# A change to a kernel

A Trainium2 kernel in Tile for eight cores. Each change is traced through the code before it is run; then its result is given, and at the end why.

## The inputs

From the reference program:

~~~python
kernel_name = 'mk_prb_d1_jaxref_r4_b4c94a'
~~~

The reference program's inputs, by name, type and shape, before any split over the cores:

~~~text
L0_attn_x: bfloat16 [4, 2048, 256]
L0_attn_Wq: bfloat16 [256, 256]
L0_attn_bq: bfloat16 [256]
L0_attn_Wk: bfloat16 [256, 256]
L0_attn_bk: bfloat16 [256]
L0_attn_Wv: bfloat16 [256, 256]
L0_attn_bv: bfloat16 [256]
L0_attn_Wp: bfloat16 [256, 256]
L0_attn_bp: bfloat16 [256]
L0_attn_bias_table: bfloat16 [499, 16]
L0_attn_temperature: bfloat16 [1]
L0_ffn_w1: bfloat16 [1024, 256]
L0_ffn_b1: bfloat16 [1024]
L0_ffn_w2: bfloat16 [256, 1024]
L0_ffn_b2: bfloat16 [256]
~~~

## The kernel

This version passes the check below.

~~~python
import numpy as np
import concourse.bass as bass
import concourse.tile as tile
from concourse import mybir
FP = mybir.dt.float32
BF = mybir.dt.bfloat16
ALU = mybir.AluOpType
ACTF = mybir.ActivationFunctionType
AX = mybir.AxisListType
ET = mybir.EngineType
NTOK = 2048
EMB = 256
NH = 16
NHG = 4
NT = 16
WLEN = 768
SLOTS = 3
def input_shard_spec():
    return {"L0_attn_x": (("core_a", "core_b"), None, None)}
def kernel(tc, ins, outs):
    nc = tc.nc
    out = outs[0]
    pid = nc.partition_id()
    half = pid % 2
    ident_np = np.eye(128, dtype=np.float32)
    ident_d = nc.inline_tensor(ident_np, name="ident_c")
    flip_d = nc.inline_tensor(np.ascontiguousarray(ident_np[::-1]), name="flip_c")
    scr = nc.dram_tensor("bias_scr", [NH, WLEN], BF)
    scr2 = nc.dram_tensor("bias_scr2", [NH, 512], BF)
    from contextlib import ExitStack
    with ExitStack() as st:
        con = st.enter_context(tc.sbuf_pool(name="con", bufs=1))
        wk = st.enter_context(tc.sbuf_pool(name="wk", bufs=2))
        pp = st.enter_context(tc.sbuf_pool(name="pp", bufs=4))
        w1p = st.enter_context(tc.sbuf_pool(name="w1p", bufs=1))
        dr = st.enter_context(tc.tile_pool(name="dr", bufs=1, space=bass.MemoryType.DRAM))
        ps_s = st.enter_context(tc.psum_pool(name="ps_s", bufs=2))
        ps_a = st.enter_context(tc.psum_pool(name="ps_a", bufs=1))
        ps_m = st.enter_context(tc.psum_pool(name="ps_m", bufs=1))
        st.enter_context(tc.manual_schedule(engines={ET.Activation}))
        nc.scalar.preload_act_table_set("natural_log_exp_and_others")
        xo = con.tile([128, NT, EMB], BF, name="xo")
        xv = ins["L0_attn_x"][0].rearrange("(i two p) c -> two p i c", two=2, p=128)
        own = xv[bass.ds(half, 1)].rearrange("o p i c -> (o p) i c")
        oth = xv[bass.ds(1 - half, 1)].rearrange("o p i c -> (o p) i c")
        nc.sync.dma_start(out=xo[:, 0:2], in_=own[:, 0:2])
        nc.sync.dma_start(out=xo[:, 2:4], in_=own[:, 2:4])
        wraw = {}
        def load_w(nm):
            t = con.tile([128, 2, EMB], BF, name="raw" + nm)
            nc.scalar.dma_start(out=t[:], in_=ins["L0_attn_" + nm].rearrange("(k p) c -> p k c", p=128))
            wraw[nm] = t
        load_w("Wk")
        load_w("Wq")
        identf = con.tile([128, 128], FP, name="identf")
        nc.scalar.dma_start(out=identf[:], in_=ident_d[:, :])
        brow = con.tile([1, 3, NH, 32], BF, name="brow")
        nc.vector.memset(brow[:], 0.0)
        nc.vector.memset(brow[:, 1, :, 16:17], 1.0)
        tmp1 = con.tile([128, 1], BF, name="tmp1")
        nc.scalar.dma_start(out=tmp1[:], in_=ins["L0_attn_temperature"][:].partition_broadcast(128))
        with nc.allow_non_contiguous_dma(reason="padded bias rows"):
            for k, nm in enumerate(("bq", "bk", "bv")):
                nc.scalar.dma_start(out=brow[:, k, :, 0:16], in_=ins["L0_attn_" + nm].rearrange("(o h d) -> o h d", o=1, d=16))
        nc.sync.dma_start(out=xo[:, 4:8], in_=own[:, 4:8])
        load_w("Wv")
        nc.sync.dma_start(out=xo[:, 8:12], in_=oth[:, 0:4])
        nc.sync.dma_start(out=xo[:, 12:16], in_=oth[:, 4:8])
        wpad = {}
        for nm in ("Wk", "Wq"):
            t = con.tile([128, 2, NH, 32], BF, name="pad" + nm)
            nc.gpsimd.memset(t[:], 0.0)
            wpad[nm] = t
        ident = con.tile([128, 128], BF, name="ident")
        nc.vector.tensor_copy(ident[:], identf[:])
        epsb = con.tile([128, 1], FP, name="epsb")
        nc.vector.memset(epsb[:], 1e-5)
        one1 = con.tile([1, 1], BF, name="one1")
        nc.vector.memset(one1[:], 1.0)
        vt = con.tile([128, NT, NH, 32], BF, name="vt")
        for c in range(4):
            nc.gpsimd.memset(vt[:, 4 * c:4 * c + 4, :, 16:32], 1.0)
        flipf = con.tile([128, 128], FP, name="flipf")
        flip = con.tile([128, 128], BF, name="flip")
        tab = con.tile([128, 4, NH], BF, name="tab")
        nc.gpsimd.memset(tab[:], 0.0)
        wp_pad = con.tile([128, NHG, EMB], BF, name="wp_pad")
        nc.gpsimd.memset(wp_pad[:], 0.0)
        w1n = con.tile([128, 8, EMB], BF, name="w1n")
        w2n = con.tile([128, 2, 1024], BF, name="w2n")
        bpb = con.tile([128, EMB], BF, name="bpb")
        b2b = con.tile([128, EMB], BF, name="b2b")
        b1b = con.tile([128, 8], BF, name="b1b")
        def late_loads():
            nc.sync.dma_start(out=flipf[:], in_=flip_d[:, :])
            tv = ins["L0_attn_bias_table"]
            nc.sync.dma_start(out=tab[:, 0:3, :], in_=tv[0:384, :].rearrange("(k p) h -> p k h", p=128))
            nc.sync.dma_start(out=tab[0:115, 3, :], in_=tv[384:499, :])
            nc.vector.tensor_copy(flip[:], flipf[:])
        def later_loads():
            nc.sync.dma_start(out=w1n[:], in_=ins["L0_ffn_w1"].rearrange("(t p) c -> p t c", p=128))
            nc.sync.dma_start(out=w2n[:], in_=ins["L0_ffn_w2"].rearrange("(t p) c -> p t c", p=128))
            wpv = ins["L0_attn_Wp"].rearrange("(g j d) c -> j d g c", j=4, d=16)
            for j in range(4):
                nc.sync.dma_start(out=wp_pad[32 * j:32 * j + 16, :, :], in_=wpv[j])
            nc.sync.dma_start(out=bpb[:], in_=ins["L0_attn_bp"][:].partition_broadcast(128))
            nc.sync.dma_start(out=b2b[:], in_=ins["L0_ffn_b2"][:].partition_broadcast(128))
            with nc.allow_non_contiguous_dma(reason="tiny"):
                nc.sync.dma_start(out=b1b[:], in_=ins["L0_ffn_b1"].rearrange("(t p) -> p t", p=128))
        late_loads()
        sc = con.tile([128, 1], FP, name="sc")
        bqk = con.tile([128, 3, NHG], FP, name="bqk")
        bv_b = con.tile([128, NHG], BF, name="bv_b")
        def small_consts():
            nc.vector.tensor_scalar(sc[:], tmp1[:], 0.1, 10.0, op0=ALU.max, op1=ALU.min)
            nc.vector.reciprocal(sc[:], sc[:])
            nc.vector.tensor_scalar_mul(sc[:], sc[:], 1.0 / 16.0)
            for nm in ("Wk", "Wq"):
                nc.scalar.copy(wpad[nm][:, :, :, 0:16], wraw[nm][:].rearrange("p k (h d) -> p k h d", d=16))
            pbias = ps_m.tile([128, 3, NHG], FP, name="M")
            for k in range(3):
                for g in range(NHG):
                    nc.tensor.matmul(pbias[:, k, g:g + 1], brow[:, k, 4 * g:4 * g + 4, :].rearrange("o h d -> o (h d)"), one1[:], start=True, stop=True)
            nc.vector.tensor_copy(bqk[:], pbias[:])
            nc.vector.tensor_copy(bv_b[:], pbias[:, 2, :])
        mv = con.tile([128, NT, 2], FP, name="mv")
        rstd = con.tile([128, NT], FP, name="rstd")
        xnT = con.tile([128, 2, NTOK], BF, name="xnT")
        kT = con.tile([128, NHG, NTOK], BF, name="kT")
        qT = con.tile([128, NHG, 1024], BF, name="qT")
        def ln_stats(c):
            for i in range(4 * c, 4 * c + 4):
                bs = wk.tile([128, 6], FP, name="bs")
                nc.vector.bn_stats(bs[:], xo[:, i, :])
                nc.vector.bn_aggr(mv[:, i, :], bs[:])
            s = slice(4 * c, 4 * c + 4)
            nc.scalar.activation(rstd[:, s], mv[:, s, 1], ACTF.Ln, bias=epsb[:])
            nc.scalar.activation(rstd[:, s], rstd[:, s], ACTF.Exp, scale=-0.5)
        def ln_apply(c):
            xn = wk.tile([128, 4, EMB], BF, name="xn")
            for i in range(4 * c, 4 * c + 4):
                eng = nc.vector if c == 0 else nc.gpsimd
                eng.tensor_scalar(xn[:, i - 4 * c, :], xo[:, i, :], mv[:, i, 0:1], rstd[:, i:i + 1], op0=ALU.subtract, op1=ALU.mult)
            for k in range(2):
                pt = ps_m.tile([128, 512], BF, name="M")
                for ii in range(4):
                    nc.tensor.transpose(pt[:, 128 * ii:128 * ii + 128], xn[:, ii, 128 * k:128 * k + 128], ident[:])
                if c == 0 and k == 1:
                    nc.scalar.copy(xnT[:, k, 512 * c:512 * c + 512], pt[:])
                else:
                    nc.vector.tensor_copy(xnT[:, k, 512 * c:512 * c + 512], pt[:])
        def proj_k(c, g, pool=None):
            p = (pool or ps_m).tile([128, 512], FP, name="S" if pool is ps_s else "M")
            for k in range(2):
                nc.tensor.matmul(p[:], wpad["Wk"][:, k, 4 * g:4 * g + 4, :].rearrange("p h d -> p (h d)"), xnT[:, k, 512 * c:512 * c + 512], start=(k == 0), stop=(k == 1))
            nc.vector.tensor_scalar_add(kT[:, g, 512 * c:512 * c + 512], p[:], bqk[:, 1, g:g + 1])
        def proj_q(c, g, pool=None):
            p = (pool or ps_m).tile([128, 512], FP, name="S" if pool is ps_s else "M")
            for k in range(2):
                nc.tensor.matmul(p[:], wpad["Wq"][:, k, 4 * g:4 * g + 4, :].rearrange("p h d -> p (h d)"), xnT[:, k, 512 * c:512 * c + 512], start=(k == 0), stop=(k == 1))
            nc.vector.tensor_scalar(qT[:, g, 512 * c:512 * c + 512], p[:], bqk[:, 0, g:g + 1], sc[:], op0=ALU.add, op1=ALU.mult)
        def proj_v(i):
            p = ps_m.tile([128, EMB], FP, name="M")
            for k in range(2):
                nc.tensor.matmul(p[:], xnT[:, k, 128 * i:128 * i + 128], wraw["Wv"][:, k, :], start=(k == 0), stop=(k == 1))
            nc.vector.tensor_copy(vt[:, i, :, 0:16], p[:].rearrange("p (h d) -> p h d", d=16))
        def chunk_rest(c):
            proj_k(c, 0)
            if c == 0:
                proj_q(0, 0)
            for i in range(4 * c, 4 * c + 4):
                proj_v(i)
        ln_stats(0)
        small_consts()
        ln_apply(0)
        proj_k(0, 0, ps_s)
        proj_q(0, 0, ps_s)
        ln_stats(1)
        ln_stats(2)
        for i in range(4):
            proj_v(i)
        biasT = con.tile([128, 4, NH, 128], BF, name="biasT")
        wext = con.tile([NH, WLEN], FP, name="wext")
        whl = con.tile([NH, WLEN], BF, name="whl")
        t498 = con.tile([NH, 1], FP, name="t498")
        def bias_prep():
            pb = ps_m.tile([NH, 512], BF, name="M")
            for k in range(4):
                nc.tensor.transpose(pb[:, 128 * k:128 * k + 128], tab[:, k, :], ident[:])
            nc.gpsimd.memset(wext[:], 0.0)
            nc.vector.tensor_copy(t498[:], pb[:, 498:499])
            nc.vector.tensor_scalar(wext[:, 0:499], pb[:, 0:499], t498[:], sc[0:NH, :], op0=ALU.subtract, op1=ALU.mult)
            nc.vector.tensor_copy(whl[:], wext[:])
            nc.sync.dma_start(out=scr[:, :], in_=whl[:])
            nc.sync.dma_start(out=scr2[:, :], in_=whl[:, bass.ds(half * 256, 512)])
            sa, sb = scr[:, :], scr2[:, :]
            for blk in range(4):
                if blk < 2:
                    src = bass.AP(sa.tensor, 128 * (1 + 2 * blk), [[1, 128], [WLEN, NH], [1, 128]])
                else:
                    src = bass.AP(sb.tensor, 256 * (blk - 2), [[1, 128], [512, NH], [1, 128]])
                nc.sync.dma_start(out=biasT[:, blk], in_=src)
        KORD = [0, 1, 2, 3, 4, 5, 8, 9, 10, 11, 12, 13, 6, 7, 14, 15]
        BIAS = {(6, 0): 1, (7, 0): 0, (7, 1): 1, (14, 0): 3, (15, 0): 2, (15, 1): 3}
        alpha1 = con.tile([128, 8], FP, name="alpha1")
        b1 = con.tile([128, 8], FP, name="b1")
        w1T = con.tile([128, 2, 1024], BF, name="w1T")
        w2T = con.tile([128, 8, EMB], BF, name="w2T")
        al2 = con.tile([128, EMB], FP, name="al2")
        hT = con.tile([128, 8, 1024], BF, name="hT")
        base = con.tile([128, 8, EMB], FP, name="base")
        cb = con.tile([128, EMB], FP, name="cb")
        def ffn_prep():
            nc.vector.tensor_copy(b1[:], b1b[:])
            nc.vector.tensor_reduce(alpha1[:], w1n[:], axis=AX.X, op=ALU.add, apply_absolute_value=True)
            nc.vector.tensor_scalar_mul(alpha1[:], alpha1[:], 1.0 / EMB)
            sg = w1p.tile([128, 8, EMB], BF, name="sg")
            sl = w1p.tile([128, 8, EMB], BF, name="sl")
            nc.vector.tensor_scalar(sg[:], w1n[:], 0.0, None, op0=ALU.is_gt)
            nc.vector.tensor_scalar(sl[:], w1n[:], 0.0, None, op0=ALU.is_lt)
            nc.vector.tensor_sub(sg[:], sg[:], sl[:])
            for k in range(2):
                for q in range(2):
                    pt = ps_m.tile([128, 512], BF, name="M")
                    for t in range(4):
                        nc.tensor.transpose(pt[:, 128 * t:128 * t + 128], sg[:, 4 * q + t, 128 * k:128 * k + 128], ident[:])
                    nc.vector.tensor_copy(w1T[:, k, 512 * q:512 * q + 512], pt[:])
            w2r = w1p.tile([128, 8, EMB], BF, name="w2r")
            for q in range(4):
                pt = ps_m.tile([128, 2, EMB], BF, name="M")
                for t in range(2):
                    for d in range(2):
                        nc.tensor.transpose(pt[:, t, 128 * d:128 * d + 128], w2n[:, d, 128 * (2 * q + t):128 * (2 * q + t) + 128], ident[:])
                nc.vector.tensor_copy(w2r[:, 2 * q:2 * q + 2, :], pt[:])
            sg2 = w1p.tile([128, 8, EMB], BF, name="sg")
            sl2 = w1p.tile([128, 8, EMB], BF, name="sl")
            nc.vector.tensor_scalar(sg2[:], w2r[:], 0.0, None, op0=ALU.is_gt)
            nc.vector.tensor_scalar(sl2[:], w2r[:], 0.0, None, op0=ALU.is_lt)
            nc.vector.tensor_sub(w2T[:], sg2[:], sl2[:])
            ab = w1p.tile([128, 8, EMB], BF, name="sg")
            nc.vector.tensor_mul(ab[:], w2T[:], w2r[:])
            ones = con.tile([128, 128], BF, name="ones")
            nc.vector.memset(ones[:], 1.0 / 1024.0)
            pa = ps_m.tile([128, EMB], FP, name="M")
            for t in range(8):
                nc.tensor.matmul(pa[:], ones[:], ab[:, t, :], start=(t == 0), stop=(t == 7))
            nc.vector.tensor_copy(al2[:], pa[:])
            bvr = con.tile([128, NHG, 128], BF, name="bvr")
            nc.vector.tensor_copy(bvr[:], bv_b[:].unsqueeze(2).to_broadcast([128, NHG, 128]))
            pc = ps_m.tile([128, EMB], FP, name="M")
            for g in range(NHG):
                nc.tensor.matmul(pc[:], bvr[:, g, :], wp_pad[:, g, :], start=(g == 0), stop=(g == NHG - 1))
            nc.vector.tensor_add(cb[:], pc[:], bpb[:])
            nc.vector.tensor_add(cb[:], cb[:], b2b[:])
        def ffn_up():
            for t in range(8):
                p = ps_s.tile([128, 2, 512], FP, name="S")
                for c in range(2):
                    for k in range(2):
                        nc.tensor.matmul(p[:, c, :], w1T[:, k, 128 * t:128 * t + 128], xnT[:, k, 512 * c:512 * c + 512], start=(k == 0), stop=(k == 1))
                nc.scalar.activation(hT[:, t, :].rearrange("p (c f) -> p c f", c=2), p[:], ACTF.Gelu, bias=b1[:, t:t + 1], scale=alpha1[:, t:t + 1])
        def ffn_down():
            for i in range(8):
                p = ps_m.tile([128, EMB], FP, name="M")
                for t in range(8):
                    nc.tensor.matmul(p[:], hT[:, t, 128 * i:128 * i + 128], w2T[:, t, :], start=(t == 0), stop=(t == 7))
                xb = wk.tile([128, EMB], FP, name="xb")
                nc.gpsimd.tensor_tensor(xb[:], xo[:, i, :], cb[:], op=ALU.add)
                nc.vector.tensor_mul(base[:, i, :], p[:], al2[:])
                nc.gpsimd.tensor_tensor(base[:, i, :], base[:, i, :], xb[:], op=ALU.add)
        QB = [(0, 512), (512, 256), (768, 128), (896, 128)]
        attT = con.tile([128, NHG, 1024], BF, name="attT")
        ob = con.tile([128, 8, EMB], BF, name="ob")
        mask = [16 + (i % 16) for i in range(32)]
        units = []
        for bi, (q0, qw) in enumerate(QB):
            m = 512 // qw
            for g in range(NHG):
                for kg in range(NT // m):
                    for j in range(4):
                        units.append((bi, g, kg, j))
        state = {}
        def finish_head_group(bi, g):
            q0, qw = QB[bi]
            acc = state.pop((bi, g))
            accs = wk.tile([128, 512], FP, name="accs")
            nc.vector.tensor_copy(accs[:, 0:qw], acc[:, 0:qw])
            den = wk.tile([128, 512], FP, name="den")
            nc.vector.stream_shuffle(den[:, 0:qw], accs[:, 0:qw], mask)
            nc.vector.reciprocal(den[:, 0:qw], den[:, 0:qw])
            nc.vector.tensor_mul(attT[:, g, q0:q0 + qw], accs[:, 0:qw], den[:, 0:qw])
        def finish_block(bi):
            q0, qw = QB[bi]
            i0, n = q0 // 128, qw // 128
            for i in range(i0, i0 + n):
                p = ps_m.tile([128, EMB], FP, name="M")
                for g in range(NHG):
                    nc.tensor.matmul(p[:], attT[:, g, 128 * i:128 * i + 128], wp_pad[:, g, :], start=(g == 0), stop=(g == NHG - 1))
                nc.vector.tensor_add(ob[:, i, :], p[:], base[:, i, :])
            mine = ob[:, i0:i0 + n, :].rearrange("p i c -> p (i c)")
            every = dr.tile([128, 8, n * EMB], BF, name="every%d" % bi)
            with tc.collective(replica_groups=[list(range(8))], shared_outs=[every[:]], sems=1) as cc:
                (recv,) = cc.sems
                inc = cc.remote_dma_broadcast_einops(every[:], mine, remote_sem=recv, repeat="R p f -> S p R f")
                cc.wait_inc(recv, inc, acquire=[every[:]])
            ov = out.rearrange("b (i two p) c -> p b two i c", two=2, p=128)
            ev = every[:].rearrange("p (b two) (i c) -> p b two i c", two=2, c=EMB)
            for b in range(4):
                for t in range(2):
                    nc.sync.dma_start(out=ov[:, b, t, i0:i0 + n, :], in_=ev[:, b, t])
        def attn_tile(tu):
            S = ps_s.tile([128, SLOTS, 512], FP, name="S")
            P = pp.tile([128, SLOTS, 512], BF, name="P")
            n = len(tu)
            for z in range(4):
                for s, (bi, g, kg, j) in enumerate(tu):
                    q0, qw = QB[bi]
                    m = 512 // qw
                    if z >= m:
                        continue
                    r = slice(32 * j, 32 * j + 32)
                    kt = KORD[kg * m + z]
                    nc.tensor.matmul(S[:, s, z * qw:(z + 1) * qw], kT[r, g, 128 * kt:128 * kt + 128], qT[r, g, q0:q0 + qw], start=True, stop=True, tile_position=(32 * j, 0))
            for s, (bi, g, kg, j) in enumerate(tu):
                q0, qw = QB[bi]
                m = 512 // qw
                for z in range(m):
                    kt = KORD[kg * m + z]
                    for il in range(2):
                        if (kt, il) in BIAS and q0 <= 128 * il < q0 + qw:
                            a = z * qw + 128 * il - q0
                            nc.tensor.matmul(S[:, s, a:a + 128], flip[:], biasT[:, BIAS[(kt, il)], 4 * g + j, :], start=False, stop=True, skip_group_check=True)
            nc.scalar.activation(P[:, 0:n, :], S[:, 0:n, :], ACTF.Exp)
            for s, (bi, g, kg, j) in enumerate(tu):
                q0, qw = QB[bi]
                m = 512 // qw
                if (bi, g) not in state:
                    state[(bi, g)] = ps_a.tile([128, 512], FP, name="acc")
                acc = state[(bi, g)]
                for z in range(m):
                    kt = KORD[kg * m + z]
                    nc.tensor.matmul(acc[32 * j:32 * j + 32, 0:qw], vt[:, kt, 4 * g + j, :], P[:, s, z * qw:(z + 1) * qw], start=(kg * m + z == 0), stop=(kg * m + z == NT - 1), tile_position=(0, 32 * j))
                if kg == NT // m - 1 and j == 3:
                    finish_head_group(bi, g)
                    if g == NHG - 1:
                        finish_block(bi)
        tiles = [units[i:i + SLOTS] for i in range(0, len(units), SLOTS)]
        for ti, tu in enumerate(tiles):
            if ti == 0:
                ln_apply(1)
                chunk_rest(1)
                bias_prep()
                later_loads()
                ln_apply(2)
            if ti == 4:
                ln_stats(3)
                chunk_rest(2)
            if ti == 8:
                ln_apply(3)
                chunk_rest(3)
            if ti == 16:
                for g in range(1, NHG):
                    for c in range(4):
                        proj_k(c, g)
                    proj_q(0, g)
                for g in range(NHG):
                    proj_q(1, g)
                ffn_prep()
            if ti == 43:
                ffn_up()
                ffn_down()
            attn_tile(tu)
~~~

## The check

Each version is built for the chip and then run in the instruction-level simulator with its race detector on. The run must end, and the outputs must be finite and agree with the reference within bounds. A version can fail by a data race, a semaphore race, a deadlock, NaN or inf, wrong values, a read of memory that it has not written, or a refusal by the build. The simulator fills memory that was never written with NaN and refuses most reads of bytes that still belong to an earlier tile. Tile gives a tile its slot at its first write; tiles of one tag take their slots in the order in which the code first writes them, while other ready work may be reordered; a deadlock over slots is found when the kernel is built.

## Change 1, to the kernel above

~~~diff
--- before.py
+++ after.py
@@ -2,6 +2,7 @@
 import concourse.bass as bass
 import concourse.tile as tile
 from concourse import mybir
+from contextlib import ExitStack
 FP = mybir.dt.float32
 BF = mybir.dt.bfloat16
 ALU = mybir.AluOpType
@@ -15,6 +16,10 @@
 NT = 16
 WLEN = 768
 SLOTS = 3
+QB = [(0, 512), (512, 256), (768, 128), (896, 128)]
+KORD = [0, 1, 2, 3, 4, 5, 8, 9, 10, 11, 12, 13, 6, 7, 14, 15]
+BIAS = {(6, 0): 1, (7, 0): 0, (7, 1): 1, (14, 0): 3, (15, 0): 2, (15, 1): 3}
+GELU_AT = 41
 def input_shard_spec():
     return {"L0_attn_x": (("core_a", "core_b"), None, None)}
 def kernel(tc, ins, outs):
@@ -27,7 +32,6 @@
     flip_d = nc.inline_tensor(np.ascontiguousarray(ident_np[::-1]), name="flip_c")
     scr = nc.dram_tensor("bias_scr", [NH, WLEN], BF)
     scr2 = nc.dram_tensor("bias_scr2", [NH, 512], BF)
-    from contextlib import ExitStack
     with ExitStack() as st:
         con = st.enter_context(tc.sbuf_pool(name="con", bufs=1))
         wk = st.enter_context(tc.sbuf_pool(name="wk", bufs=2))
@@ -37,7 +41,7 @@
         ps_s = st.enter_context(tc.psum_pool(name="ps_s", bufs=2))
         ps_a = st.enter_context(tc.psum_pool(name="ps_a", bufs=1))
         ps_m = st.enter_context(tc.psum_pool(name="ps_m", bufs=1))
-        st.enter_context(tc.manual_schedule(engines={ET.Activation}))
+        st.enter_context(tc.manual_schedule(engines={ET.Activation, ET.PE, ET.DVE, ET.Pool}))
         nc.scalar.preload_act_table_set("natural_log_exp_and_others")
         xo = con.tile([128, NT, EMB], BF, name="xo")
         xv = ins["L0_attn_x"][0].rearrange("(i two p) c -> two p i c", two=2, p=128)
@@ -46,57 +50,59 @@
         nc.sync.dma_start(out=xo[:, 0:2], in_=own[:, 0:2])
         nc.sync.dma_start(out=xo[:, 2:4], in_=own[:, 2:4])
         wraw = {}
-        def load_w(nm):
+        def load_w(nm, eng):
             t = con.tile([128, 2, EMB], BF, name="raw" + nm)
-            nc.scalar.dma_start(out=t[:], in_=ins["L0_attn_" + nm].rearrange("(k p) c -> p k c", p=128))
+            eng.dma_start(out=t[:], in_=ins["L0_attn_" + nm].rearrange("(k p) c -> p k c", p=128))
             wraw[nm] = t
-        load_w("Wk")
-        load_w("Wq")
+        load_w("Wk", nc.scalar)
+        load_w("Wq", nc.scalar)
         identf = con.tile([128, 128], FP, name="identf")
         nc.scalar.dma_start(out=identf[:], in_=ident_d[:, :])
         brow = con.tile([1, 3, NH, 32], BF, name="brow")
-        nc.vector.memset(brow[:], 0.0)
-        nc.vector.memset(brow[:, 1, :, 16:17], 1.0)
+        nc.gpsimd.memset(brow[:], 0.0)
+        nc.gpsimd.memset(brow[:, 1, :, 16:17], 1.0)
         tmp1 = con.tile([128, 1], BF, name="tmp1")
-        nc.scalar.dma_start(out=tmp1[:], in_=ins["L0_attn_temperature"][:].partition_broadcast(128))
         with nc.allow_non_contiguous_dma(reason="padded bias rows"):
-            for k, nm in enumerate(("bq", "bk", "bv")):
-                nc.scalar.dma_start(out=brow[:, k, :, 0:16], in_=ins["L0_attn_" + nm].rearrange("(o h d) -> o h d", o=1, d=16))
-        nc.sync.dma_start(out=xo[:, 4:8], in_=own[:, 4:8])
-        load_w("Wv")
+            for k, nm in enumerate(("bq", "bk")):
+                nc.sync.dma_start(out=brow[:, k, :, 0:16], in_=ins["L0_attn_" + nm].rearrange("(o h d) -> o h d", o=1, d=16))
+            nc.sync.dma_start(out=tmp1[:], in_=ins["L0_attn_temperature"][:].partition_broadcast(128))
+            nc.sync.dma_start(out=xo[:, 4:8], in_=own[:, 4:8])
+            load_w("Wv", nc.sync)
+            nc.sync.dma_start(out=brow[:, 2, :, 0:16], in_=ins["L0_attn_bv"].rearrange("(o h d) -> o h d", o=1, d=16))
         nc.sync.dma_start(out=xo[:, 8:12], in_=oth[:, 0:4])
+        tab = con.tile([128, 4, NH], BF, name="tab")
+        nc.gpsimd.memset(tab[:], 0.0)
+        tv = ins["L0_attn_bias_table"]
+        nc.sync.dma_start(out=tab[:, 0:3, :], in_=tv[0:384, :].rearrange("(k p) h -> p k h", p=128))
+        nc.sync.dma_start(out=tab[0:115, 3, :], in_=tv[384:499, :])
         nc.sync.dma_start(out=xo[:, 12:16], in_=oth[:, 4:8])
+        flipf = con.tile([128, 128], FP, name="flipf")
+        nc.sync.dma_start(out=flipf[:], in_=flip_d[:, :])
         wpad = {}
         for nm in ("Wk", "Wq"):
             t = con.tile([128, 2, NH, 32], BF, name="pad" + nm)
             nc.gpsimd.memset(t[:], 0.0)
             wpad[nm] = t
-        ident = con.tile([128, 128], BF, name="ident")
-        nc.vector.tensor_copy(ident[:], identf[:])
         epsb = con.tile([128, 1], FP, name="epsb")
         nc.vector.memset(epsb[:], 1e-5)
         one1 = con.tile([1, 1], BF, name="one1")
         nc.vector.memset(one1[:], 1.0)
+        ones = con.tile([128, 128], BF, name="ones")
+        nc.vector.memset(ones[:], 1.0 / 1024.0)
         vt = con.tile([128, NT, NH, 32], BF, name="vt")
-        for c in range(4):
-            nc.gpsimd.memset(vt[:, 4 * c:4 * c + 4, :, 16:32], 1.0)
-        flipf = con.tile([128, 128], FP, name="flipf")
+        nc.gpsimd.memset(vt[:, 0:4, :, 16:32], 1.0)
         flip = con.tile([128, 128], BF, name="flip")
-        tab = con.tile([128, 4, NH], BF, name="tab")
-        nc.gpsimd.memset(tab[:], 0.0)
+        ident = con.tile([128, 128], BF, name="ident")
         wp_pad = con.tile([128, NHG, EMB], BF, name="wp_pad")
-        nc.gpsimd.memset(wp_pad[:], 0.0)
         w1n = con.tile([128, 8, EMB], BF, name="w1n")
         w2n = con.tile([128, 2, 1024], BF, name="w2n")
         bpb = con.tile([128, EMB], BF, name="bpb")
         b2b = con.tile([128, EMB], BF, name="b2b")
         b1b = con.tile([128, 8], BF, name="b1b")
-        def late_loads():
-            nc.sync.dma_start(out=flipf[:], in_=flip_d[:, :])
-            tv = ins["L0_attn_bias_table"]
-            nc.sync.dma_start(out=tab[:, 0:3, :], in_=tv[0:384, :].rearrange("(k p) h -> p k h", p=128))
-            nc.sync.dma_start(out=tab[0:115, 3, :], in_=tv[384:499, :])
-            nc.vector.tensor_copy(flip[:], flipf[:])
+        sc = con.tile([128, 1], FP, name="sc")
+        bqk = con.tile([128, 3, NHG], FP, name="bqk")
+        bqs = con.tile([128, NHG], FP, name="bqs")
+        bv_b = con.tile([128, NHG], BF, name="bv_b")
         def later_loads():
             nc.sync.dma_start(out=w1n[:], in_=ins["L0_ffn_w1"].rearrange("(t p) c -> p t c", p=128))
             nc.sync.dma_start(out=w2n[:], in_=ins["L0_ffn_w2"].rearrange("(t p) c -> p t c", p=128))
@@ -107,90 +113,65 @@
             nc.sync.dma_start(out=b2b[:], in_=ins["L0_ffn_b2"][:].partition_broadcast(128))
             with nc.allow_non_contiguous_dma(reason="tiny"):
                 nc.sync.dma_start(out=b1b[:], in_=ins["L0_ffn_b1"].rearrange("(t p) -> p t", p=128))
-        late_loads()
-        sc = con.tile([128, 1], FP, name="sc")
-        bqk = con.tile([128, 3, NHG], FP, name="bqk")
-        bv_b = con.tile([128, NHG], BF, name="bv_b")
-        def small_consts():
-            nc.vector.tensor_scalar(sc[:], tmp1[:], 0.1, 10.0, op0=ALU.max, op1=ALU.min)
-            nc.vector.reciprocal(sc[:], sc[:])
-            nc.vector.tensor_scalar_mul(sc[:], sc[:], 1.0 / 16.0)
-            for nm in ("Wk", "Wq"):
-                nc.scalar.copy(wpad[nm][:, :, :, 0:16], wraw[nm][:].rearrange("p k (h d) -> p k h d", d=16))
-            pbias = ps_m.tile([128, 3, NHG], FP, name="M")
-            for k in range(3):
-                for g in range(NHG):
-                    nc.tensor.matmul(pbias[:, k, g:g + 1], brow[:, k, 4 * g:4 * g + 4, :].rearrange("o h d -> o (h d)"), one1[:], start=True, stop=True)
-            nc.vector.tensor_copy(bqk[:], pbias[:])
-            nc.vector.tensor_copy(bv_b[:], pbias[:, 2, :])
         mv = con.tile([128, NT, 2], FP, name="mv")
         rstd = con.tile([128, NT], FP, name="rstd")
         xnT = con.tile([128, 2, NTOK], BF, name="xnT")
         kT = con.tile([128, NHG, NTOK], BF, name="kT")
         qT = con.tile([128, NHG, 1024], BF, name="qT")
-        def ln_stats(c):
-            for i in range(4 * c, 4 * c + 4):
-                bs = wk.tile([128, 6], FP, name="bs")
-                nc.vector.bn_stats(bs[:], xo[:, i, :])
-                nc.vector.bn_aggr(mv[:, i, :], bs[:])
+        xns = {}
+        def st_tile(i):
+            bs = wk.tile([128, 6], FP, name="bs")
+            nc.vector.bn_stats(bs[:], xo[:, i, :])
+            nc.vector.bn_aggr(mv[:, i, :], bs[:])
+        def ln_rstd(c):
             s = slice(4 * c, 4 * c + 4)
             nc.scalar.activation(rstd[:, s], mv[:, s, 1], ACTF.Ln, bias=epsb[:])
             nc.scalar.activation(rstd[:, s], rstd[:, s], ACTF.Exp, scale=-0.5)
         def ln_apply(c):
-            xn = wk.tile([128, 4, EMB], BF, name="xn")
-            for i in range(4 * c, 4 * c + 4):
-                eng = nc.vector if c == 0 else nc.gpsimd
-                eng.tensor_scalar(xn[:, i - 4 * c, :], xo[:, i, :], mv[:, i, 0:1], rstd[:, i:i + 1], op0=ALU.subtract, op1=ALU.mult)
+            xns[c] = wk.tile([128, 4, EMB], BF, name="xn")
+            for z in range(4):
+                i = 4 * c + z
+                eng = nc.vector if (c == 0 and z != 3) else nc.gpsimd
+                eng.tensor_scalar(xns[c][:, z, :], xo[:, i, :], mv[:, i, 0:1], rstd[:, i:i + 1], op0=ALU.subtract, op1=ALU.mult)
+        def transp(c, pool, nm, split=False):
+            pt = pool.tile([128, 2, 512], BF, name=nm)
             for k in range(2):
-                pt = ps_m.tile([128, 512], BF, name="M")
-                for ii in range(4):
-                    nc.tensor.transpose(pt[:, 128 * ii:128 * ii + 128], xn[:, ii, 128 * k:128 * k + 128], ident[:])
-                if c == 0 and k == 1:
-                    nc.scalar.copy(xnT[:, k, 512 * c:512 * c + 512], pt[:])
-                else:
-                    nc.vector.tensor_copy(xnT[:, k, 512 * c:512 * c + 512], pt[:])
-        def proj_k(c, g, pool=None):
-            p = (pool or ps_m).tile([128, 512], FP, name="S" if pool is ps_s else "M")
+                for z in range(4):
+                    nc.tensor.transpose(pt[:, k, 128 * z:128 * z + 128], xns[c][:, z, 128 * k:128 * k + 128], ident[:])
+            cs = slice(512 * c, 512 * c + 512)
+            if split:
+                nc.vector.tensor_copy(xnT[:, 0, cs], pt[:, 0, :])
+                nc.scalar.copy(xnT[:, 1, cs], pt[:, 1, :])
+            else:
+                nc.vector.tensor_copy(xnT[:, :, cs], pt[:])
+        def proj_mm(p, nm, c, g):
             for k in range(2):
-                nc.tensor.matmul(p[:], wpad["Wk"][:, k, 4 * g:4 * g + 4, :].rearrange("p h d -> p (h d)"), xnT[:, k, 512 * c:512 * c + 512], start=(k == 0), stop=(k == 1))
+                nc.tensor.matmul(p, wpad[nm][:, k, 4 * g:4 * g + 4, :].rearrange("p h d -> p (h d)"), xnT[:, k, 512 * c:512 * c + 512], start=(k == 0), stop=(k == 1))
+        def proj_k(c, g):
+            p = ps_m.tile([128, 512], FP, name="M")
+            proj_mm(p[:], "Wk", c, g)
             nc.vector.tensor_scalar_add(kT[:, g, 512 * c:512 * c + 512], p[:], bqk[:, 1, g:g + 1])
-        def proj_q(c, g, pool=None):
-            p = (pool or ps_m).tile([128, 512], FP, name="S" if pool is ps_s else "M")
-            for k in range(2):
-                nc.tensor.matmul(p[:], wpad["Wq"][:, k, 4 * g:4 * g + 4, :].rearrange("p h d -> p (h d)"), xnT[:, k, 512 * c:512 * c + 512], start=(k == 0), stop=(k == 1))
+        def proj_q(c, g):
+            p = ps_m.tile([128, 512], FP, name="M")
+            proj_mm(p[:], "Wq", c, g)
             nc.vector.tensor_scalar(qT[:, g, 512 * c:512 * c + 512], p[:], bqk[:, 0, g:g + 1], sc[:], op0=ALU.add, op1=ALU.mult)
         def proj_v(i):
-            p = ps_m.tile([128, EMB], FP, name="M")
-            for k in range(2):
-                nc.tensor.matmul(p[:], xnT[:, k, 128 * i:128 * i + 128], wraw["Wv"][:, k, :], start=(k == 0), stop=(k == 1))
-            nc.vector.tensor_copy(vt[:, i, :, 0:16], p[:].rearrange("p (h d) -> p h d", d=16))
-        def chunk_rest(c):
-            proj_k(c, 0)
-            if c == 0:
-                proj_q(0, 0)
-            for i in range(4 * c, 4 * c + 4):
-                proj_v(i)
-        ln_stats(0)
-        small_consts()
-        ln_apply(0)
-        proj_k(0, 0, ps_s)
-        proj_q(0, 0, ps_s)
-        ln_stats(1)
-        ln_stats(2)
-        for i in range(4):
-            proj_v(i)
+            p = ps_m.tile([128, 2, EMB], FP, name="M")
+            for z in range(2):
+                for k in range(2):
+                    nc.tensor.matmul(p[:, z, :], xnT[:, k, 128 * (i + z):128 * (i + z) + 128], wraw["Wv"][:, k, :], start=(k == 0), stop=(k == 1))
+            nc.vector.tensor_copy(vt[:, i:i + 2, :, 0:16], p[:].rearrange("p z (h d) -> p z h d", d=16))
         biasT = con.tile([128, 4, NH, 128], BF, name="biasT")
         wext = con.tile([NH, WLEN], FP, name="wext")
         whl = con.tile([NH, WLEN], BF, name="whl")
         t498 = con.tile([NH, 1], FP, name="t498")
         def bias_prep():
+            nc.vector.tensor_copy(flip[:], flipf[:])
             pb = ps_m.tile([NH, 512], BF, name="M")
             for k in range(4):
                 nc.tensor.transpose(pb[:, 128 * k:128 * k + 128], tab[:, k, :], ident[:])
-            nc.gpsimd.memset(wext[:], 0.0)
             nc.vector.tensor_copy(t498[:], pb[:, 498:499])
-            nc.vector.tensor_scalar(wext[:, 0:499], pb[:, 0:499], t498[:], sc[0:NH, :], op0=ALU.subtract, op1=ALU.mult)
-            nc.vector.tensor_copy(whl[:], wext[:])
+            nc.vector.tensor_scalar(whl[:, 0:499], pb[:, 0:499], t498[:], sc[0:NH, :], op0=ALU.subtract, op1=ALU.mult)
             nc.sync.dma_start(out=scr[:, :], in_=whl[:])
             nc.sync.dma_start(out=scr2[:, :], in_=whl[:, bass.ds(half * 256, 512)])
             sa, sb = scr[:, :], scr2[:, :]
@@ -200,8 +181,6 @@
                 else:
                     src = bass.AP(sb.tensor, 256 * (blk - 2), [[1, 128], [512, NH], [1, 128]])
                 nc.sync.dma_start(out=biasT[:, blk], in_=src)
-        KORD = [0, 1, 2, 3, 4, 5, 8, 9, 10, 11, 12, 13, 6, 7, 14, 15]
-        BIAS = {(6, 0): 1, (7, 0): 0, (7, 1): 1, (14, 0): 3, (15, 0): 2, (15, 1): 3}
         alpha1 = con.tile([128, 8], FP, name="alpha1")
         b1 = con.tile([128, 8], FP, name="b1")
         w1T = con.tile([128, 2, 1024], BF, name="w1T")
@@ -210,65 +189,63 @@
         hT = con.tile([128, 8, 1024], BF, name="hT")
         base = con.tile([128, 8, EMB], FP, name="base")
         cb = con.tile([128, EMB], FP, name="cb")
-        def ffn_prep():
-            nc.vector.tensor_copy(b1[:], b1b[:])
-            nc.vector.tensor_reduce(alpha1[:], w1n[:], axis=AX.X, op=ALU.add, apply_absolute_value=True)
-            nc.vector.tensor_scalar_mul(alpha1[:], alpha1[:], 1.0 / EMB)
-            sg = w1p.tile([128, 8, EMB], BF, name="sg")
-            sl = w1p.tile([128, 8, EMB], BF, name="sl")
-            nc.vector.tensor_scalar(sg[:], w1n[:], 0.0, None, op0=ALU.is_gt)
-            nc.vector.tensor_scalar(sl[:], w1n[:], 0.0, None, op0=ALU.is_lt)
-            nc.vector.tensor_sub(sg[:], sg[:], sl[:])
+        sg = w1p.tile([128, 8, EMB], BF, name="sg")
+        sl = w1p.tile([128, 8, EMB], BF, name="sl")
+        w2r = w1p.tile([128, 8, EMB], BF, name="w2r")
+        bvr = con.tile([128, NHG, 128], BF, name="bvr")
+        def f_alpha(z):
+            s = slice(2 * z, 2 * z + 2)
+            nc.vector.tensor_reduce(alpha1[:, s], w1n[:, s, :], axis=AX.X, op=ALU.add, apply_absolute_value=True)
+            if z == 3:
+                nc.vector.tensor_scalar_mul(alpha1[:], alpha1[:], 1.0 / EMB)
+                nc.vector.tensor_copy(b1[:], b1b[:])
+        def f_sign(dst, src, z):
+            s = slice(4 * z, 4 * z + 4)
+            nc.vector.tensor_scalar(sg[:, s, :], src[:, s, :], 0.0, None, op0=ALU.is_gt)
+            nc.vector.tensor_scalar(sl[:, s, :], src[:, s, :], 0.0, None, op0=ALU.is_lt)
+            nc.vector.tensor_sub(dst[:, s, :], sg[:, s, :], sl[:, s, :])
+        def f_w1t(q):
+            pt = ps_m.tile([128, 2, 512], BF, name="M")
             for k in range(2):
-                for q in range(2):
-                    pt = ps_m.tile([128, 512], BF, name="M")
-                    for t in range(4):
-                        nc.tensor.transpose(pt[:, 128 * t:128 * t + 128], sg[:, 4 * q + t, 128 * k:128 * k + 128], ident[:])
-                    nc.vector.tensor_copy(w1T[:, k, 512 * q:512 * q + 512], pt[:])
-            w2r = w1p.tile([128, 8, EMB], BF, name="w2r")
-            for q in range(4):
-                pt = ps_m.tile([128, 2, EMB], BF, name="M")
-                for t in range(2):
-                    for d in range(2):
-                        nc.tensor.transpose(pt[:, t, 128 * d:128 * d + 128], w2n[:, d, 128 * (2 * q + t):128 * (2 * q + t) + 128], ident[:])
-                nc.vector.tensor_copy(w2r[:, 2 * q:2 * q + 2, :], pt[:])
-            sg2 = w1p.tile([128, 8, EMB], BF, name="sg")
-            sl2 = w1p.tile([128, 8, EMB], BF, name="sl")
-            nc.vector.tensor_scalar(sg2[:], w2r[:], 0.0, None, op0=ALU.is_gt)
-            nc.vector.tensor_scalar(sl2[:], w2r[:], 0.0, None, op0=ALU.is_lt)
-            nc.vector.tensor_sub(w2T[:], sg2[:], sl2[:])
-            ab = w1p.tile([128, 8, EMB], BF, name="sg")
-            nc.vector.tensor_mul(ab[:], w2T[:], w2r[:])
-            ones = con.tile([128, 128], BF, name="ones")
-            nc.vector.memset(ones[:], 1.0 / 1024.0)
+                for t in range(4):
+                    nc.tensor.transpose(pt[:, k, 128 * t:128 * t + 128], sg[:, 4 * q + t, 128 * k:128 * k + 128], ident[:])
+            nc.vector.tensor_copy(w1T[:, :, 512 * q:512 * q + 512], pt[:])
+        def f_w2t(q):
+            pt = ps_m.tile([128, 4, EMB], BF, name="M")
+            for t in range(4):
+                for d in range(2):
+                    nc.tensor.transpose(pt[:, t, 128 * d:128 * d + 128], w2n[:, d, 128 * (4 * q + t):128 * (4 * q + t) + 128], ident[:])
+            nc.vector.tensor_copy(w2r[:, 4 * q:4 * q + 4, :], pt[:])
+        def f_abs(z):
+            s = slice(4 * z, 4 * z + 4)
+            nc.vector.tensor_mul(sg[:, s, :], w2T[:, s, :], w2r[:, s, :])
+        def f_al2():
             pa = ps_m.tile([128, EMB], FP, name="M")
             for t in range(8):
-                nc.tensor.matmul(pa[:], ones[:], ab[:, t, :], start=(t == 0), stop=(t == 7))
+                nc.tensor.matmul(pa[:], ones[:], sg[:, t, :], start=(t == 0), stop=(t == 7))
             nc.vector.tensor_copy(al2[:], pa[:])
-            bvr = con.tile([128, NHG, 128], BF, name="bvr")
+        def f_cb():
             nc.vector.tensor_copy(bvr[:], bv_b[:].unsqueeze(2).to_broadcast([128, NHG, 128]))
             pc = ps_m.tile([128, EMB], FP, name="M")
             for g in range(NHG):
                 nc.tensor.matmul(pc[:], bvr[:, g, :], wp_pad[:, g, :], start=(g == 0), stop=(g == NHG - 1))
             nc.vector.tensor_add(cb[:], pc[:], bpb[:])
             nc.vector.tensor_add(cb[:], cb[:], b2b[:])
-        def ffn_up():
+            for i in range(8):
+                nc.gpsimd.tensor_tensor(base[:, i, :], xo[:, i, :], cb[:], op=ALU.add)
+        def f_up(t):
+            p = ps_s.tile([128, 2, 512], FP, name="S")
+            for c in range(2):
+                for k in range(2):
+                    nc.tensor.matmul(p[:, c, :], w1T[:, k, 128 * t:128 * t + 128], xnT[:, k, 512 * c:512 * c + 512], start=(k == 0), stop=(k == 1))
+            nc.scalar.activation(hT[:, t, :].rearrange("p (c f) -> p c f", c=2), p[:], ACTF.Gelu, bias=b1[:, t:t + 1], scale=alpha1[:, t:t + 1])
+        def f_down(i):
+            p = ps_m.tile([128, EMB], FP, name="M")
             for t in range(8):
-                p = ps_s.tile([128, 2, 512], FP, name="S")
-                for c in range(2):
-                    for k in range(2):
-                        nc.tensor.matmul(p[:, c, :], w1T[:, k, 128 * t:128 * t + 128], xnT[:, k, 512 * c:512 * c + 512], start=(k == 0), stop=(k == 1))
-                nc.scalar.activation(hT[:, t, :].rearrange("p (c f) -> p c f", c=2), p[:], ACTF.Gelu, bias=b1[:, t:t + 1], scale=alpha1[:, t:t + 1])
-        def ffn_down():
-            for i in range(8):
-                p = ps_m.tile([128, EMB], FP, name="M")
-                for t in range(8):
-                    nc.tensor.matmul(p[:], hT[:, t, 128 * i:128 * i + 128], w2T[:, t, :], start=(t == 0), stop=(t == 7))
-                xb = wk.tile([128, EMB], FP, name="xb")
-                nc.gpsimd.tensor_tensor(xb[:], xo[:, i, :], cb[:], op=ALU.add)
-                nc.vector.tensor_mul(base[:, i, :], p[:], al2[:])
-                nc.gpsimd.tensor_tensor(base[:, i, :], base[:, i, :], xb[:], op=ALU.add)
-        QB = [(0, 512), (512, 256), (768, 128), (896, 128)]
+                nc.tensor.matmul(p[:], hT[:, t, 128 * i:128 * i + 128], w2T[:, t, :], start=(t == 0), stop=(t == 7))
+            yb = wk.tile([128, EMB], FP, name="yb")
+            nc.vector.tensor_mul(yb[:], p[:], al2[:])
+            nc.vector.tensor_add(base[:, i, :], base[:, i, :], yb[:])
         attT = con.tile([128, NHG, 1024], BF, name="attT")
         ob = con.tile([128, 8, EMB], BF, name="ob")
         mask = [16 + (i % 16) for i in range(32)]
@@ -279,24 +256,22 @@
                 for kg in range(NT // m):
                     for j in range(4):
                         units.append((bi, g, kg, j))
+        tiles = [units[i:i + SLOTS] for i in range(0, len(units), SLOTS)]
         state = {}
-        def finish_head_group(bi, g):
+        fill = []
+        dfill = []
+        def norm_piece(bi, g, accs, den, a, w):
             q0, qw = QB[bi]
-            acc = state.pop((bi, g))
-            accs = wk.tile([128, 512], FP, name="accs")
-            nc.vector.tensor_copy(accs[:, 0:qw], acc[:, 0:qw])
-            den = wk.tile([128, 512], FP, name="den")
-            nc.vector.stream_shuffle(den[:, 0:qw], accs[:, 0:qw], mask)
-            nc.vector.reciprocal(den[:, 0:qw], den[:, 0:qw])
-            nc.vector.tensor_mul(attT[:, g, q0:q0 + qw], accs[:, 0:qw], den[:, 0:qw])
-        def finish_block(bi):
+            nc.vector.reciprocal(den[:, a:a + w], den[:, a:a + w])
+            nc.vector.tensor_mul(attT[:, g, q0 + a:q0 + a + w], accs[:, a:a + w], den[:, a:a + w])
+        def out_tile(i):
+            p = ps_m.tile([128, EMB], FP, name="M")
+            for g in range(NHG):
+                nc.tensor.matmul(p[:], attT[:, g, 128 * i:128 * i + 128], wp_pad[:, g, :], start=(g == 0), stop=(g == NHG - 1))
+            nc.vector.tensor_add(ob[:, i, :], p[:], base[:, i, :])
+        def send_block(bi):
             q0, qw = QB[bi]
             i0, n = q0 // 128, qw // 128
-            for i in range(i0, i0 + n):
-                p = ps_m.tile([128, EMB], FP, name="M")
-                for g in range(NHG):
-                    nc.tensor.matmul(p[:], attT[:, g, 128 * i:128 * i + 128], wp_pad[:, g, :], start=(g == 0), stop=(g == NHG - 1))
-                nc.vector.tensor_add(ob[:, i, :], p[:], base[:, i, :])
             mine = ob[:, i0:i0 + n, :].rearrange("p i c -> p (i c)")
             every = dr.tile([128, 8, n * EMB], BF, name="every%d" % bi)
             with tc.collective(replica_groups=[list(range(8))], shared_outs=[every[:]], sems=1) as cc:
@@ -308,10 +283,21 @@
             for b in range(4):
                 for t in range(2):
                     nc.sync.dma_start(out=ov[:, b, t, i0:i0 + n, :], in_=ev[:, b, t])
-        def attn_tile(tu):
+        def finish_head_group(bi, g):
+            q0, qw = QB[bi]
+            acc = state.pop((bi, g))
+            accs = wk.tile([128, 512], FP, name="accs")
+            nc.vector.tensor_copy(accs[:, 0:qw], acc[:, 0:qw])
+            den = wk.tile([128, 512], FP, name="den")
+            nc.vector.stream_shuffle(den[:, 0:qw], accs[:, 0:qw], mask)
+            for a in range(0, qw, 128):
+                dfill.append(lambda a=a: norm_piece(bi, g, accs, den, a, 128))
+            if g == NHG - 1:
+                for i in range(q0 // 128, (q0 + qw) // 128):
+                    dfill.append(lambda i=i: out_tile(i))
+                dfill.append(lambda: send_block(bi))
+        def emit_S(tu):
             S = ps_s.tile([128, SLOTS, 512], FP, name="S")
-            P = pp.tile([128, SLOTS, 512], BF, name="P")
-            n = len(tu)
             for z in range(4):
                 for s, (bi, g, kg, j) in enumerate(tu):
                     q0, qw = QB[bi]
@@ -330,43 +316,102 @@
                         if (kt, il) in BIAS and q0 <= 128 * il < q0 + qw:
                             a = z * qw + 128 * il - q0
                             nc.tensor.matmul(S[:, s, a:a + 128], flip[:], biasT[:, BIAS[(kt, il)], 4 * g + j, :], start=False, stop=True, skip_group_check=True)
+            return S
+        def emit_exp(tu, S):
+            P = pp.tile([128, SLOTS, 512], BF, name="P")
+            n = len(tu)
             nc.scalar.activation(P[:, 0:n, :], S[:, 0:n, :], ACTF.Exp)
-            for s, (bi, g, kg, j) in enumerate(tu):
+            return P
+        def emit_AV(tu, P):
+            for key in sorted(set(u[:2] for u in tu)):
+                bi, g = key
                 q0, qw = QB[bi]
                 m = 512 // qw
-                if (bi, g) not in state:
-                    state[(bi, g)] = ps_a.tile([128, 512], FP, name="acc")
-                acc = state[(bi, g)]
+                if key not in state:
+                    state[key] = ps_a.tile([128, 512], FP, name="acc")
+                acc = state[key]
                 for z in range(m):
-                    kt = KORD[kg * m + z]
-                    nc.tensor.matmul(acc[32 * j:32 * j + 32, 0:qw], vt[:, kt, 4 * g + j, :], P[:, s, z * qw:(z + 1) * qw], start=(kg * m + z == 0), stop=(kg * m + z == NT - 1), tile_position=(0, 32 * j))
-                if kg == NT // m - 1 and j == 3:
+                    for s, (ub, ug, kg, j) in enumerate(tu):
+                        if (ub, ug) != key:
+                            continue
+                        n = kg * m + z
+                        nc.tensor.matmul(acc[32 * j:32 * j + 32, 0:qw], vt[:, KORD[n], 4 * g + j, :], P[:, s, z * qw:(z + 1) * qw], start=(n == 0), stop=(n == NT - 1), tile_position=(0, 32 * j))
+                if any(u[:2] == key and u[2] == NT // m - 1 and u[3] == 3 for u in tu):
                     finish_head_group(bi, g)
-                    if g == NHG - 1:
-                        finish_block(bi)
-        tiles = [units[i:i + SLOTS] for i in range(0, len(units), SLOTS)]
-        for ti, tu in enumerate(tiles):
-            if ti == 0:
-                ln_apply(1)
-                chunk_rest(1)
-                bias_prep()
-                later_loads()
-                ln_apply(2)
-            if ti == 4:
-                ln_stats(3)
-                chunk_rest(2)
-            if ti == 8:
-                ln_apply(3)
-                chunk_rest(3)
-            if ti == 16:
-                for g in range(1, NHG):
-                    for c in range(4):
-                        proj_k(c, g)
-                    proj_q(0, g)
-                for g in range(NHG):
-                    proj_q(1, g)
-                ffn_prep()
-            if ti == 43:
-                ffn_up()
-                ffn_down()
-            attn_tile(tu)
+        for i in range(4):
+            st_tile(i)
+        ln_rstd(0)
+        for nm in ("Wk", "Wq"):
+            nc.scalar.copy(wpad[nm][:, :, :, 0:16], wraw[nm][:].rearrange("p k (h d) -> p k h d", d=16))
+        nc.vector.tensor_copy(ident[:], identf[:])
+        st_tile(4)
+        ln_apply(0)
+        transp(0, ps_s, "S", split=True)
+        nc.vector.tensor_scalar(sc[:], tmp1[:], 0.1, 10.0, op0=ALU.max, op1=ALU.min)
+        nc.vector.reciprocal(sc[:], sc[:])
+        nc.vector.tensor_scalar_mul(sc[:], sc[:], 1.0 / 16.0)
+        pbias = ps_m.tile([128, 3, NHG], FP, name="M")
+        for k in range(3):
+            for g in range(NHG):
+                nc.tensor.matmul(pbias[:, k, g:g + 1], brow[:, k, 4 * g:4 * g + 4, :].rearrange("o h d -> o (h d)"), one1[:], start=True, stop=True)
+        nc.vector.tensor_copy(bqk[:], pbias[:])
+        nc.vector.tensor_copy(bv_b[:], pbias[:, 2, :])
+        nc.vector.tensor_scalar_mul(bqs[:], bqk[:, 0, :], sc[:])
+        pk = ps_s.tile([128, SLOTS, 512], FP, name="S")
+        proj_mm(pk[:, 0, :], "Wk", 0, 0)
+        proj_mm(pk[:, 1, :], "Wq", 0, 0)
+        for i in range(5, 8):
+            st_tile(i)
+        nc.vector.tensor_scalar_add(kT[:, 0, 0:512], pk[:, 0, :], bqk[:, 1, 0:1])
+        nc.scalar.activation(qT[:, 0, 0:512], pk[:, 1, :], ACTF.Identity, bias=bqs[:, 0:1], scale=sc[:])
+        ln_rstd(1)
+        ln_apply(1)
+        nc.gpsimd.memset(vt[:, 4:16, :, 16:32], 1.0)
+        nc.gpsimd.memset(wp_pad[:], 0.0)
+        nc.gpsimd.memset(whl[:], 0.0)
+        later_loads()
+        fill += [lambda: proj_v(0), lambda: transp(1, ps_m, "M"), lambda: proj_v(2), lambda: proj_k(1, 0),
+                 bias_prep, lambda: proj_v(4), lambda: transp(2, ps_m, "M"), lambda: proj_k(2, 0),
+                 lambda: proj_v(8), lambda: proj_v(10), lambda: transp(3, ps_m, "M"), lambda: proj_k(3, 0),
+                 lambda: proj_v(12), lambda: proj_v(14), lambda: proj_v(6)]
+        def kq(g):
+            return [lambda c=c: proj_k(c, g) for c in range(4)] + [lambda: proj_q(0, g)]
+        fill += kq(1)
+        fill += [lambda: f_sign(sg, w1n, 0), lambda: f_sign(sg, w1n, 1), lambda: f_w1t(0), lambda: f_w1t(1)]
+        fill += [lambda z=z: f_alpha(z) for z in range(4)]
+        fill += [lambda: f_w2t(0), lambda: f_w2t(1), lambda: f_sign(w2T, w2r, 0), lambda: f_sign(w2T, w2r, 1),
+                 lambda: f_abs(0), lambda: f_abs(1), f_al2, f_cb] + kq(2)
+        fill2 = [lambda i=i: f_down(i) for i in range(8)] + kq(3) + [lambda g=g: proj_q(1, g) for g in range(4)]
+        prev = None
+        for t, tu in enumerate(tiles):
+            if t == GELU_AT:
+                while fill:
+                    fill.pop(0)()
+                for u in range(2):
+                    f_up(u)
+                emit_AV(*prev)
+                prev = None
+                for u in range(2, 8):
+                    f_up(u)
+                fill += fill2
+            S = emit_S(tu)
+            if prev is not None:
+                emit_AV(*prev)
+            if fill:
+                fill.pop(0)()
+            if t == 1:
+                for i in range(8, 12):
+                    st_tile(i)
+            if t == 4:
+                for i in range(12, 16):
+                    st_tile(i)
+            if t in (3, 6):
+                ln_rstd(2 + (t == 6))
+                ln_apply(2 + (t == 6))
+            if dfill and (len(fill) == 0 or t % 2):
+                dfill.pop(0)()
+            P = emit_exp(tu, S)
+            prev = (tu, P)
+        emit_AV(*prev)
+        while dfill:
+            dfill.pop(0)()
~~~

### Trace

1. The diff, hunk by hunk.
   - QB, KORD, BIAS and the ExitStack import move to module level, and `GELU_AT = 41` is new.
   - `manual_schedule` gains PE, DVE and Pool.
   - Loads move between the scalar and sync queues. The `brow`, `tab`, `vt`, `wp_pad` and `whl` memsets are on Pool at new places.
   - `small_consts` is inlined, `bqs` is added, and `qT` for chunk 0 of group 0 is made by an ACT Identity.
   - LayerNorm is split into `st_tile`, `ln_rstd`, `ln_apply` and `transp`. `transp` and the FFN transposes use [128,2,512] or [128,4,256] BF tiles under tag M, or S for chunk 0. `proj_v` takes two tiles at a time.
   - `bias_prep` writes `whl` directly; `wext` is no longer written.
   - The FFN becomes pieces on one `sg`/`sl` pair. `base` starts as xo+cb, and `yb` replaces `xb`.
   - Attention is split into `emit_S`, `emit_exp` and `emit_AV`, one tile late, with queues `fill` and `dfill`.

2. Constants and names. QB, KORD and BIAS hold the same values. `wext` has no reader left. The closures bind `a=a`, `i=i`, `c=c`, `g=g`, `z=z`; `bi`, `g`, `accs`, `den` are locals of one `finish_head_group` call, so deferred calls see their own values.

3. Does in-order issue on four engines create a cycle? A cycle needs an instruction waiting on one traced later, and slot releases are the only candidates.
   - Tag M (1 slot): each user writes the tile and evacuates it inside one function, so all accessors precede the next tile's first write.
   - Tag S (2 slots): the sequence is `transp(0)`, `pk`, S(0), S(1), and so on. S(t) is read by `emit_exp` at the end of iteration t, before S(t+2).
   - At t=41, `f_up(0)` and `f_up(1)` follow the exps of tiles 39 and 40. P(40) is consumed by `emit_AV(*prev)`, then `prev = None`.
   - `acc` (1 slot): tile 21 holds units 63, 64, 65. `sorted(set(...))` handles (0,0) first, and `finish_head_group` copies `acc` before (0,1) writes its own.
   No backward wait appears among these.

4. Can deferred normalization hold `accs`/`den` (2 slots) too long? Units number 256+128+64+64 = 512, giving 171 tiles, the last with two units.
   - Group (0,0) ends at unit 63, with its AV at t=22; its four pieces pop at 23, 25, 27, 29. (0,1) ends at t=43.
   - (0,3) ends at unit 255, tile 85, with AV at t=86. Four pieces, four `out_tile` and a send pop at 86..94; (1,0) ends at t=96.
   - Block 1 ends at t=128 with five entries, done at 132; (2,0) ends at t=134. Block 2 ends at t=150 with three.
   A third `accs` always comes after the first one's pieces. FIFO popping also puts all `attT` pieces before `out_tile`.

5. Is each `kT`, `qT` and `vt` written before its reader in trace order? Entry k of `fill` pops at t=k, after `emit_S(t)`.
   - kt 4 is first used by unit 16, tile 5: `transp(1)` at 1, `proj_k(1,0)` at 3.
   - kt 8: unit 24, tile 8. `proj_k(2,0)` is index 7, popped after `emit_S(7)` and before `emit_S(8)`.
   - kt 12: unit 40, tile 13; index 11. kt 6 and 14 lie in chunks 1 and 3, done.
   - `vt`: AV(0) is traced at t=1 after `proj_v(0)` at 0. kt 2 is AV(2) at t=3 against `proj_v(2)` at 2. kt 4 is AV(5) at 6 against index 5. kt 8 is AV(8) at 9 against index 8. kt 10 is AV(10) at 11 against 9. kt 12 is AV(13) at 14 against 12. kt 6 is AV(16) at 17 against 14. kt 14 comes later, against 13.
   - Group 1 starts in tile 21; kq(1) is indices 15..19. Group 2 starts with unit 128 in tile 42; kq(2) is 36..40. The list has 15+5+4+4+8+5 = 41 entries, so it is empty at t=41.
   - Group 3 is in tile 64; `fill2` has 17 entries at 41..57, including `proj_q(1,g)`, needed in tile 85.
   The tightest margins are one iteration, and all hold.

6. LayerNorm inputs. `st_tile(8..11)` is traced at t=1, `ln_rstd(2)` and `ln_apply(2)` at t=3, `transp(2)` at 6. Chunk 3 has stats at t=4, apply at 6, transpose at 10. Tag `xn` has 2 slots: xns[2] at t=3 needs xns[0], read before the loop; xns[3] at t=6 needs xns[1], read at t=1. Closed.

7. PSUM shapes and accumulation bits. [128,2,512] BF is 2048 bytes, one bank; [128,4,256] BF likewise. PSUM stays at 6+1+1 = 8 banks.
   - In `proj_v` the second z's `start` clears bits over the bank, as the Trainium skill's PSUM page says, but group z=0 has finished and clearing leaves data.
   - In `emit_AV` with z outside s, three consecutive units have distinct j, hence distinct quadrants, and n ascends per j.
   - Bias matmuls with `start=False` touch only il 0 and 1, i.e. bi=0 with m=1: one starting matmul per bank comes before them.

8. With `split=True`, DVE reads `pt[:, 0, :]` and ACT reads `pt[:, 1, :]` of one bank. Is that a collision? The PSUM page says reads against reads by two engines on one bank collide. Both lie in one Tile tensor, whose bank tracker serializes same-bank pairs of different engines. `pk[:, 0]` and `pk[:, 1]` are separate banks besides. No unordered pair remains.

9. Values and legality.
   - `bqs` = bq·sc, so Identity gives sc·p + bq·sc, equal to (p+bq)·sc; both pointers are FP. The Trainium skill's ScalarE page says cheap functions such as identity fill every table set.
   - `whl` is zeroed by Pool before the loop; DVE then writes columns 0:499 at t=4, and the DMAs read up to 768. Rounding is one cast, as before. `flip` and `biasT` first serve kt 6 at tile 16.
   - Pool operands (`xo`, `cb`, `base`, `xn`, memsets) are all SBUF. `brow` and `tab` memsets precede their DMAs, and `wp_pad` precedes `later_loads`. `vt` ones cover 0:4 and 4:16.

10. FFN pieces. `f_sign(sg, w1n, z)` comes before `f_w1t`, which reads `sg`; the later `f_sign(w2T, w2r, z)` rewrites `sg` after those transposes, and `f_abs` puts |w2| there for `f_al2`. `f_cb` writes `base` at t=35; `f_down` adds `yb` from t=41, after all eight `f_up`. `out_tile` starts at t=90. The sum is the same as p·al2 + xo + cb.

11. `send_block` keeps the collective's lines. Each core traces the four sends in the same order, and Pool has no later work that a peer's arrival depends on. The final drain runs `norm_piece`, `out_tile(7)`, `send_block(3)`.

12. Weighing: no certain or possible fault was found. The riskiest new access is the lagged schedule's `kT` read of chunk 2 in tile 8, closed by `proj_k(2, 0)` at index 7; next is the split read of one PSUM bank, closed by Tile's bank ordering. What remains is the builder's handling of manual order on four engines around the collective, which the printed lines do not contradict. The forecast is a pass.

Verdict before the run: it passes the check (chance of passing: 85 in 100).

### Result

The version passed the check.

## Why change 1 passed

A near version deadlocked:

~~~text
concourse.bass_interp.DeadlockException: Deadlock detected!
Tile acc_2032 (needed by I-2033, InstMatmult from kernel.py::336) is waiting for a slot of tag 'acc' (without tag= or offset=, a tile's tag is its name) of pool 'ps_a' (bufs=1); all of that tag's slots are held by acc_1877.
If the tiles on a line above must be live at the same time, raise bufs= for their tag or give some of them another tag.
Core 0, ins I-2034, InstMatmult from kernel.py::336 deadlocked waiting for instruction I-2033, InstMatmult from kernel.py::336 to start in instruction I-2034
[cut]
~~~

From that version to this one (the hunks that bear on the fault; 2 others are left out):

~~~diff
--- before.py
+++ after.py
@@ -324,17 +324,19 @@
             return P
         def emit_AV(tu, P):
-            for z in range(4):
-                for s, (bi, g, kg, j) in enumerate(tu):
-                    q0, qw = QB[bi]
-                    m = 512 // qw
-                    if z >= m:
-                        continue
-                    if (bi, g) not in state:
-                        state[(bi, g)] = ps_a.tile([128, 512], FP, name="acc")
-                    acc = state[(bi, g)]
-                    n = kg * m + z
-                    nc.tensor.matmul(acc[32 * j:32 * j + 32, 0:qw], vt[:, KORD[n], 4 * g + j, :], P[:, s, z * qw:(z + 1) * qw], start=(n == 0), stop=(n == NT - 1), tile_position=(0, 32 * j))
-                    if n == NT - 1 and j == 3:
-                        finish_head_group(bi, g)
+            for key in sorted(set(u[:2] for u in tu)):
+                bi, g = key
+                q0, qw = QB[bi]
+                m = 512 // qw
+                if key not in state:
+                    state[key] = ps_a.tile([128, 512], FP, name="acc")
+                acc = state[key]
+                for z in range(m):
+                    for s, (ub, ug, kg, j) in enumerate(tu):
+                        if (ub, ug) != key:
+                            continue
+                        n = kg * m + z
+                        nc.tensor.matmul(acc[32 * j:32 * j + 32, 0:qw], vt[:, KORD[n], 4 * g + j, :], P[:, s, z * qw:(z + 1) * qw], start=(n == 0), stop=(n == NT - 1), tile_position=(0, 32 * j))
+                if any(u[:2] == key and u[2] == NT // m - 1 and u[3] == 3 for u in tu):
+                    finish_head_group(bi, g)
         for i in range(4):
             st_tile(i)
~~~

The easiest place to break is the single `acc` slot, where a tile straddles two head groups and `m` exceeds 1. In block 1, `m = 2` and each group has 32 units, so (1,1) ends at unit 319. That is slot 1 of tile 106, and unit 320 of (1,2) is slot 2.

The passing code runs one key to the end: `for key in sorted(set(u[:2] for u in tu))`, all `z`, then `finish_head_group(bi, g)`, whose `tensor_copy(accs...)` is traced before the next key's first write of `acc`.

The near version ran `for z in range(4)` outside the units. At `z=0` it wrote n=14 of (1,1), then opened (1,2)'s `acc`. The old `acc` still had its n=15 matmuls (units 318 and 319) and its copy to come. PE is under `manual_schedule`, so the new matmul held back the ones that the freeing copy waits on. The message bears this out: `acc_2032` waits, `bufs=1`, held by `acc_1877`, and I-2034 waits for I-2033 to start. Tile 106 is the likely pair, since the message names no group: block 0 has `m = 1`, and (1,0) ends at unit 287, slot 2 of tile 95, straddling nothing.

The rule comes from the slot statement of the check: a slot is taken at first write. The message names the matmul that needed it.

On a chip. No chip run of this version is shown, and a pass in the simulator leaves that open.

The trace in hindsight. Step 3 decided it: it cites `sorted(set(...))` with the copy coming before the next group's first `acc` write. Its example, tile 21 (units 63, 64, 65), has `m = 1`, where the near version's loop would also have finished (0,0) first. The first straddling tile with `m = 2`, tile 106, was not run by hand, so the reason is right but its example does not exercise the risk. Step 7 noticed z outside s but asked only about quadrants and the order of n per j, not about the slot.

Step 11 rested on a guess that Pool has no later work a peer depends on; three more `send_block` calls follow the first, and the engine that issues them is not printed. The guess is not needed for `cc.wait_inc` itself: by default it executes nothing and holds no engine, and this core's later accesses to `every` wait for the count. The pass settles, for the simulator, the split bank read of step 8 and the order around the collective.

To carry over. When accumulation is reordered over a tile of mixed units and the accumulator tag has one slot under a manual engine order, run by hand the first tile that straddles two groups with more than one step per unit, and check that the old accumulator's last write and read come before the new one's first write.
